# A change to a kernel

A Trainium2 kernel in Tile. Each change is traced through the code before it is run; then its result is given, and at the end why.

## The inputs

From the reference program:

~~~python
kernel_name = 'mk_adaln_d2_jaxref_r8_9d8ab7'
~~~

The reference program's inputs, by name, type and shape:

~~~text
L0_attn_x: float32 [8, 512, 128]
L0_attn_ln1_w: float32 [128]
L0_attn_ln1_b: float32 [128]
L0_attn_ln2_w: float32 [128]
L0_attn_ln2_b: float32 [128]
L0_attn_q_w: float32 [128, 128]
L0_attn_q_b: float32 [128]
L0_attn_k_w: float32 [128, 128]
L0_attn_k_b: float32 [128]
L0_attn_v_w: float32 [128, 128]
L0_attn_v_b: float32 [128]
L0_attn_o_w: float32 [128, 128]
L0_attn_o_b: float32 [128]
L0_attn_in_proj_w: float32 [128, 512]
L0_attn_conv_w: float32 [256, 4]
L0_attn_conv_b: float32 [256]
L0_attn_x_proj_w: float32 [256, 40]
L0_attn_dt_w: float32 [8, 256]
L0_attn_dt_b: float32 [256]
L0_attn_A_log: float32 [256, 16]
L0_attn_D_param: float32 [256]
L0_attn_ssm_out_w: float32 [256, 128]
L0_attn_mix_weight: float32 [128]
L0_attn_ffn_w1: float32 [128, 512]
L0_attn_ffn_b1: float32 [512]
L0_attn_ffn_w2: float32 [512, 128]
L0_attn_ffn_b2: float32 [128]
L0_ffn_Wr1: float32 [128, 32]
L0_ffn_br1: float32 [32]
L0_ffn_Wr2: float32 [32, 8]
L0_ffn_br2: float32 [8]
L0_ffn_Ws1: float32 [128, 512]
L0_ffn_bs1: float32 [512]
L0_ffn_Ws2: float32 [512, 128]
L0_ffn_bs2: float32 [128]
L0_ffn_We1: float32 [8, 128, 512]
L0_ffn_be1: float32 [8, 512]
L0_ffn_We2: float32 [8, 512, 128]
L0_ffn_be2: float32 [8, 128]
L0_c: float32 [8, 128]
L0_wmod: float32 [128, 768]
L1_attn_Wq: float32 [128, 128]
L1_attn_bq: float32 [128]
L1_attn_Wk: float32 [128, 128]
L1_attn_bk: float32 [128]
L1_attn_Wv: float32 [128, 128]
L1_attn_bv: float32 [128]
L1_ffn_W_r: float32 [128, 128]
L1_ffn_W_k: float32 [128, 128]
L1_ffn_W_v: float32 [128, 128]
L1_ffn_mu_r: float32 [128]
L1_ffn_mu_k: float32 [128]
L1_c: float32 [8, 128]
L1_wmod: float32 [128, 768]
~~~

## The kernel

This version passes the check below. Parts that the changes do not touch are left out, as marked.

~~~python
from contextlib import ExitStack
from itertools import chain
import concourse.bass as bass
import concourse.tile as tile
from concourse import mybir
from concourse._compat import with_exitstack
F32 = mybir.dt.float32
BF16 = mybir.dt.bfloat16
U32 = mybir.dt.uint32
AF = mybir.ActivationFunctionType
ALU = mybir.AluOpType
AX = mybir.AxisListType
PSUM = bass.MemoryType.PSUM
DRAM = bass.MemoryType.DRAM
P = 128
NB = 8
T = 512
NTT = T // P
C = 128
NH, HD = 16, 8
NG = NH // 4
HV = HD + 1
DI, DS, DC, DR = 256, 16, 4, 8
NDI = DI // P
NE = 8
FF = 512
NFF = FF // P
H1, D1 = 8, 16
PADS = 65 - NB
NEG = -1.0e30
EPS = 1e-5
MIX, REST, SECOND = range(3)
_VEC = [
# ... lines 34 to 38 left out
_WA = [
# ... lines 40 to 42 left out
_WB = [("qkv", 3 * C), ("r", C), ("k", C), ("v", C)]
_ROW = [("v_b", NH * HV), ("br2", NE), ("qkv_b", 3 * C)]
_CONST = [
    ("ident", P), ("centre", P), ("mean", 1), ("den", 4), ("iota", NE),
]
_MASK = [("mask", P), ("maskT", P)]
def _cols(spec):
    at, out = 0, {}
    for name, n in spec:
        out[name] = (at, at + n)
        at += n
    return out, at
VEC, NVEC = _cols(_VEC)
WA, NWA = _cols(_WA)
WB, NWB = _cols(_WB)
ROW, NROW = _cols(_ROW)
CST, NCST = _cols(_CONST)
MSK, NMSK = _cols(_MASK)
@with_exitstack
# ... lines 62 to 78 left out
):
    nc = tc.nc
    const = ctx.enter_context(tc.tile_pool(name="const", bufs=1))
    pmm = ctx.enter_context(tc.tile_pool(name="pmm", bufs=3, space=PSUM))
    dram = ctx.enter_context(tc.tile_pool(name="dram", bufs=2, space=DRAM))
    io = ctx.enter_context(tc.tile_pool(name="io", bufs=1))
    lnp = ctx.enter_context(tc.tile_pool(name="lnp", bufs=1))
    cst_sb = const.tile([P, NCST], F32, name="cst_sb")
    nc.sync.dma_start(out=cst_sb, in_=cst)
    vec_sb = const.tile([P, NVEC], F32, name="vec_sb")
    nc.scalar.dma_start(out=vec_sb, in_=vec)
    wa_sb = const.tile([P, NWA], F32, name="wa_sb")
    nc.scalar.dma_start(out=wa_sb, in_=wa)
    dtw_sb = const.tile([DR, DI], F32, name="dtw_sb")
    nc.gpsimd.dma_start(out=dtw_sb, in_=dtw)
    wr2_sb = const.tile([32, NE], F32, name="wr2_sb")
    nc.gpsimd.dma_start(out=wr2_sb, in_=wr2)
    row_sb = const.tile([P, NROW], F32, name="row_sb")
    nc.gpsimd.dma_start(out=row_sb, in_=row.partition_broadcast(P))
    def cv(name, j=0, n=1):
        a, _ = VEC[name]
        return vec_sb[:, a + j : a + j + n]
    def cw(name):
        a, b = WA[name]
        return wa_sb[:, a:b]
    def cc(name):
        a, b = CST[name]
        return cst_sb[:, a:b]
    def crow(name):
        a, b = ROW[name]
        return row_sb[:, a:b]
# ... lines 110 to 114 left out
    ident_b = const.tile([P, P], BF16, name="ident_b")
    nc.vector.tensor_copy(ident_b, ident)
    masks_b = const.tile([P, NMSK], BF16, name="masks_b")
    mask_b, maskT_b = (masks_b[:, a:b] for a, b in (MSK["mask"], MSK["maskT"]))
    own = const.tile([P, 10 + NG + NDI * DS + NB], F32, name="own")
# ... lines 120 to 125 left out
    xT = const.tile([P, NB, T], F32, name="xT")
    def mm_tile(name):
        return pmm.tile([P, 512], F32, tag="mm", name=name)
    mods = []
    with tc.tile_pool(name="modp", bufs=1) as modp:
        msk_sb = modp.tile([P, NMSK], F32, name="msk_sb")
        nc.gpsimd.dma_start(out=msk_sb, in_=msk)
        nc.vector.tensor_copy(masks_b, msk_sb)
        for l in range(2):
            wm = modp.tile([P, 6, C], F32, name=f"wm{l}")
            nc.sync.dma_start(out=wm, in_=wmod[l].rearrange("p (j c) -> p j c", j=6))
            ct = modp.tile([P, NB], F32, name=f"ct{l}")
            nc.sync.dma_start(out=ct, in_=cT[l])
            st = modp.tile([P, NB], F32, name=f"st{l}")
# ... lines 140 to 145 left out
            md = const.tile([P, 6, NB], F32, name=f"mod{l}")
# ... lines 147 to 149 left out
            for j in (2, 5):
                sg = modp.tile([P, NB], F32, name=f"sg{l}_{j}")
                nc.vector.tensor_scalar(sg, md[:, j, :], 0.0, 2.0, ALU.is_ge, ALU.mult)
                ab = modp.tile([P, NB], F32, name=f"ab{l}_{j}")
# ... lines 154 to 159 left out
    def mod(l, j, b):
        return mods[l][:, j, b : b + 1]
# ... lines 162 to 172 left out
    def weave(*parts):
        live = []
        for k, (pieces, whole, begin, end) in enumerate(parts):
            live.append([begin, k, iter(pieces), (end - begin) / whole])
        while live:
            part = min(live)
            cost = next(part[2], None)
            if cost is None:
                live.remove(part)
            else:
                part[0] += cost * part[3]
    marks = []
    def mark(ins):
        marks[:] = [ins.ins]
    def paced(pieces):
        pieces, cost = iter(pieces), 0.0
        while cost is not None:
            if marks:
                with tc.issue_after(marks[0]):
                    cost = next(pieces, None)
            else:
                cost = next(pieces, None)
            if cost is not None:
                yield cost
    def alone(*parts):
        for _ in chain(*parts):
            pass
    def normalised(src, name, lane, cost=0.9, n=T, ring=mm_tile, wait=0.0):
        mps = ring(f"{name}_m")[:, :n]
        to = mps if len(src.shape) == 2 else mps.rearrange("p (a b) -> p a b", a=src.shape[1])
        nc.tensor.matmul(to, lhsT=centre, rhs=src, start=True, stop=True)
        yield cost
        sq = lnp.tile([P, T], F32, tag=f"ln_s{lane}", name=f"{name}_s")
        nc.scalar.activation(sq[:, :n], mps, AF.Square)
        d = lnp.tile([P, T], F32, tag=f"ln_d{lane}", name=f"{name}_d")[:, :n]
        nc.scalar.copy(d, mps)
        yield cost
        vps = ring(f"{name}_v")
        blocks = [(k, min(k, n - P)) for k in range(0, n, P)]
        for j, (_, lo) in enumerate(blocks):
            nc.tensor.matmul(
                vps[:, j : j + 1],
                lhsT=sq[:, lo : lo + P],
                rhs=mean_w,
                start=True,
                stop=True,
            )
        sd = lnp.tile([P, NTT], F32, tag=f"ln_r{lane}", name=f"{name}_r")
        nj = len(blocks)
        nc.vector.tensor_scalar(sd[:, :nj], vps[:, :nj], EPS, None, ALU.add)
        nc.gpsimd.tensor_tensor(sd[:, :nj], sd[:, :nj], mhalf[:, :nj], ALU.pow)
        yield cost + wait
        rps = ring(f"{name}_rb")
        for j, (k, lo) in enumerate(blocks):
            nc.tensor.matmul(
                rps[:, k : lo + P],
                lhsT=sd[:, j : j + 1].to_broadcast([P, P]),
                rhs=ident[:, k - lo :],
                start=True,
                stop=True,
            )
        nc.vector.tensor_mul(d, d, rps[:, :n])
        yield cost
        return d
    def layernorm(dst, src, scale, bias, name, lane, cost=0.9, n=T, ring=mm_tile, wait=0.0):
        d = yield from normalised(src, name, lane, cost, n, ring, wait)
        nc.scalar.activation(dst, d, AF.Identity, bias=bias, scale=scale)
        yield cost
    U = T // NB
    NQ = NB // 2
    wb_sb = const.tile([P, NWB], F32, name="wb_sb")
    at2 = []
    def cwb(name):
        lo, hi = WB[name]
        return wb_sb[:, lo:hi]
    def half(k):
        return slice(U * k, U * k + U)
    def attention2(s, at):
        hT = at.tile([P, 2, T], F32, tag="pr", name=f"hT{s}", bufs=2)[:, 0, :]
        yield from layernorm(hT, xT[:, s, :], mod(1, 1, s), mod(1, 0, s), f"lnc{s}", SECOND)
        kv = at.tile([P, NB, 2, C], F32, tag="kv", name=f"kv{s}", bufs=1)
        q = at.tile([P, NQ, C], F32, tag="q2", name=f"q2_{s}", bufs=1)
        bias = crow("qkv_b").unsqueeze(1)
        for i0 in range(0, NB, 2):
            ps = mm_tile(f"kv{s}_{i0}")
            for i in range(2):
                for k in range(2):
                    nc.tensor.matmul(
                        ps[half(k), 2 * C * i : 2 * C * (i + 1)],
                        lhsT=hT[:, (i0 + i) * U : (i0 + i + 1) * U],
                        rhs=cwb("qkv")[:, C:],
                        start=True,
                        stop=True,
                    )
            nc.vector.tensor_add(
                kv[:, i0 : i0 + 2, :, :].rearrange("p i k c -> p i (k c)"),
                ps.rearrange("p (i c) -> p i c", i=2),
                bias[:, :, C:].to_broadcast([P, 2, 2 * C]),
            )
            yield 0.9
        ps = mm_tile(f"q2{s}")
        for i in range(NQ):
            for k in range(2):
                nc.tensor.matmul(
                    ps[half(k), C * i : C * (i + 1)],
                    lhsT=hT[:, (NQ * k + i) * U : (NQ * k + i + 1) * U],
                    rhs=cwb("qkv")[:, :C],
                    start=True,
                    stop=True,
                )
        nc.vector.tensor_add(
            q, ps.rearrange("p (i c) -> p i c", i=NQ), bias[:, :, :C].to_broadcast([P, NQ, C])
        )
        yield 0.9
        yield from paced(attended(s, at, q, kv))
    def attended(s, at, q, kv):
        sc = at.tile([P, NQ, NB, H1], F32, tag="sc", name=f"sc{s}", bufs=1)
        def summed(last):
            i, pr = last
            nc.vector.tensor_reduce(
                sc[:, i, :, :].rearrange("p j h -> p (j h)"),
                pr.rearrange("p j (h d) -> p (j h) d", d=D1),
                AX.X,
                ALU.add,
            )
        last = None
        for i in range(NQ):
            pr = at.tile([P, NB, C], F32, tag="pr", name=f"pr{s}_{i}", bufs=2)
# ... lines 301 to 303 left out
            if last:
                summed(last)
            last = i, pr
            yield 1.6
        summed(last)
        scale = float(D1) ** -0.5
        s3 = [P, NQ, NB, H1]
        mx = at.tile([P, NQ, H1], F32, tag="mx", name=f"mx{s}", bufs=1)
        nc.vector.tensor_reduce(mx, sc.rearrange("p i j h -> p i h j"), AX.X, ALU.max)
        nc.vector.tensor_scalar(mx, mx, 0.0, None, ALU.max)
        nc.vector.tensor_sub(sc, sc, mx.unsqueeze(2).to_broadcast(s3))
        yield 1.6
        nc.scalar.activation(sc, sc, AF.Exp, scale=scale)
        nc.scalar.activation(mx, mx, AF.Exp, scale=-scale)
        sm = at.tile([P, NQ, H1], F32, tag="sm", name=f"sm{s}", bufs=1)
        nc.vector.tensor_reduce(sm, sc.rearrange("p i j h -> p i h j"), AX.X, ALU.add)
        nc.vector.scalar_tensor_tensor(
            sm, mx, float(PADS), sm, op0=ALU.mult, op1=ALU.add
        )
        nc.vector.reciprocal(sm, sm)
        nc.vector.tensor_mul(sc, sc, sm.unsqueeze(2).to_broadcast(s3))
        ao = at.tile([P, NQ, C], F32, tag="ao", name=f"ao1_{s}", bufs=1)
        def gathered(last):
            i, pr = last
            nc.vector.tensor_reduce(ao[:, i, :], pr.rearrange("p j c -> p c j"), AX.X, ALU.add)
        last = None
        for i in range(NQ):
            pr = at.tile([P, NB, C], F32, tag="pr", name=f"pv{s}_{i}", bufs=2)
# ... lines 332 to 340 left out
            yield 1.6
        gathered(last)
        if s == NB - 1:
            at2.append(ao)
            return
        kept = dram.tile([NB, U, C], F32, tag=f"ao{s}", name=f"kept{s}", bufs=1)
# ... lines 347 to 351 left out
    def load_x(b):
        xin = io.tile([P, NTT, C], F32, tag="xio", name=f"xin{b}")
        nc.sync.dma_start(out=xin, in_=x[b].rearrange("(j p) c -> p j c", p=P))
        ps = mm_tile(f"xT{b}")
        for j in range(NTT):
            nc.tensor.transpose(ps[:, j * P : (j + 1) * P], xin[:, j, :], ident)
        nc.scalar.copy(xT[:, b, :], ps)
    with ExitStack() as l0:
        banks = l0.enter_context(ExitStack())
        psc = banks.enter_context(tc.tile_pool(name="psc", bufs=2, space=PSUM))
        pacc = banks.enter_context(tc.tile_pool(name="pacc", bufs=1, space=PSUM))
        act = l0.enter_context(tc.tile_pool(name="act", bufs=1))
        ssm = l0.enter_context(tc.tile_pool(name="ssm", bufs=2))
        wk = l0.enter_context(tc.tile_pool(name="wk", bufs=2))
        a2 = l0.enter_context(tc.tile_pool(name="a2", bufs=2))
        mpad = const.tile([P, NTT, 4, 32], F32, name="mpad")
        nc.gpsimd.memset(mpad, 0.0)
        def quadrant(i):
            return slice(32 * i, 32 * i + 32)
        def attention(b):
            h, xn = ready[b]
            va = act.tile([P, NTT, NH * HV + 32 - HV], F32, tag="va", name=f"va{b}", bufs=2)
# ... lines 374 to 391 left out
            def projections(g):
                ps = mm_tile(f"q{b}_{g}")
                nc.tensor.matmul(
                    ps, lhsT=cw("q")[:, g * P : (g + 1) * P], rhs=xn, start=True, stop=True
                )
                qT = act.tile([P, T], F32, tag="qT", name=f"qT{b}_{g}", bufs=2)
                nc.scalar.activation(qT, ps, AF.Identity, bias=qb_s[:, g : g + 1], scale=qscale)
                yield 0.9
                ps = mm_tile(f"k{b}_{g}")
                nc.tensor.matmul(
                    ps, lhsT=cw("k")[:, g * P : (g + 1) * P], rhs=xn, start=True, stop=True
                )
                kT = act.tile([P, T], F32, tag="kT", name=f"kT{b}_{g}", bufs=2)
                nc.scalar.activation(kT, ps, AF.Identity, bias=cv("k_b", g))
                qTs[g], kTs[g] = qT, kT
                yield 0.9
            def products(name, mask, parts):
                tiles = [
                    psc.tile([P, 2, 512], F32, tag="sc", name=f"{name}_{pr}") for pr in range(2)
                ]
                for c0, n, d, lhs, rhs in parts:
                    for i in range(4):
                        nc.tensor.matmul(
                            tiles[i // 2][:, i % 2, c0 : c0 + n],
                            lhsT=lhs[quadrant(i)],
                            rhs=rhs[quadrant(i)],
                            start=True,
                            stop=False,
                        )
                    for i in range(4):
                        nc.tensor.matmul(
                            tiles[i // 2][:, i % 2, d : d + P],
                            lhsT=ident_b,
                            rhs=mask,
                            start=False,
                            stop=True,
                        )
                return tiles
            STEPS = ((0, 1), (2,), (3,))
            def maxima(g, step):
                qT, kT = qTs[g], kTs[g]
                parts, c0 = [], 0
                for qi in STEPS[step]:
                    n = (qi + 1) * P
                    parts.append((c0, n, c0 + qi * P, qT[:, qi * P : n], kT[:, :n]))
                    c0 += n
                tiles = products(f"s{b}_{g}_{step}", mask_b, parts)
                for qi, (a, n, _, _, _) in zip(STEPS[step], parts):
                    for pr in range(2):
                        mark(
                            nc.vector.tensor_reduce(
                                mpad[:, qi, 2 * pr : 2 * pr + 2, HD : HD + 1],
                                tiles[pr][:, :, a : a + n],
                                AX.X,
                                ALU.max,
                                negate=True,
                            )
                        )
                yield 0.6 + 0.25 * c0 / P
            def shifts(g):
                ps = mm_tile(f"mT{b}_{g}")
                for qi in range(NTT):
                    nc.tensor.transpose(
                        ps[:, qi * P : (qi + 1) * P],
                        mpad[:, qi, :, :].rearrange("p i d -> p (i d)"),
                        ident,
                    )
                mark(nc.vector.tensor_add(qTs[g], qTs[g], ps))
                avs[g] = pacc.tile([P, T], F32, tag="acc", name=f"av{b}_{g}")
                yield 1.2
            exs = {}
            def exponentials(g, step):
                qT, kT = qTs[g], kTs[g]
                parts, c0 = [], 0
                for qi in reversed(STEPS[len(STEPS) - 1 - step]):
                    kj = NTT - 1 - qi
                    n = T - kj * P
                    parts.append((c0, n, c0, kT[:, kj * P : (kj + 1) * P], qT[:, kj * P :]))
                    c0 += n
                tiles = products(f"e{b}_{g}_{step}", maskT_b, parts)
                ex = []
                for pr in range(2):
                    t = wk.tile([P, 2, T], F32, tag="ex", name=f"ex{b}_{g}_{step}_{pr}")
                    nc.scalar.activation(t[:, :, :c0], tiles[pr][:, :, :c0], AF.Exp)
                    ex.append(t)
                exs[g, step] = ex
                yield 0.6 + 0.25 * c0 / P
            def values(g, step):
                ex, c0 = exs.pop((g, step)), 0
                for qi in reversed(STEPS[len(STEPS) - 1 - step]):
                    kj = NTT - 1 - qi
                    n = T - kj * P
                    for i in range(4):
                        at = (4 * g + i) * HV
                        nc.tensor.matmul(
                            avs[g][quadrant(i), kj * P :],
                            lhsT=va[:, kj, at : at + 32],
                            rhs=ex[i // 2][:, i % 2, c0 : c0 + n],
                            start=(kj == 0),
                            stop=(kj == NTT - 1),
                        )
                    c0 += n
                if step == len(STEPS) - 1:
                    a = act.tile([P, T], F32, tag="at", name=f"at{b}_{g}", bufs=3)
                    nc.scalar.copy(a, avs.pop(g))
                    sums[g] = a
            def projected(g):
                a = sums.pop(g)
                dps = mm_tile(f"den{b}_{g}")
                for j in range(NTT):
                    nc.tensor.matmul(
                        dps[:, 4 * j : 4 * j + 4],
                        lhsT=a[:, j * P : (j + 1) * P],
                        rhs=den_w,
                        start=True,
                        stop=True,
                    )
                rd = wk.tile([P, NTT * 4], F32, tag="rd", name=f"rd{b}_{g}")
                nc.vector.reciprocal(rd, dps[:, : NTT * 4])
                yield 0.9
                rps = mm_tile(f"rb{b}_{g}")
                for j in range(NTT):
                    for i in range(4):
                        nc.tensor.matmul(
                            rps[quadrant(i), j * P : (j + 1) * P],
                            lhsT=rd[:, 4 * j + i : 4 * j + i + 1].to_broadcast([P, 32]),
                            rhs=ident,
                            start=True,
                            stop=True,
                        )
                mark(nc.vector.tensor_mul(a, a, rps))
                yield 0.9
                sums[g] = a
                if g % 2 == 0:
                    return
                ps = mm_tile(f"ao{b}_{g}")
                for k in (g - 1, g):
                    nc.tensor.matmul(
                        ps,
                        lhsT=cw("o")[:, k * C : (k + 1) * C],
                        rhs=sums.pop(k),
                        start=(k == g - 1),
                        stop=(k == g),
                    )
                if g == 1:
                    ao = wk.tile([P, T], F32, tag="th", name=f"ao_sb{b}")
                    nc.scalar.activation(ao, ps, AF.Identity, bias=ob_a, scale=alpha)
                    nc.gpsimd.tensor_add(h, h, ao)
                else:
                    nc.vector.scalar_tensor_tensor(h, ps, alpha, h, op0=ALU.mult, op1=ALU.add)
                yield 1.8
            yield from projections(0)
            for k in range(len(STEPS)):
                yield from maxima(0, k)
            for g in range(NG):
                yield from shifts(g)
                others = chain(
                    projections(g + 1) if g + 1 < NG else (), projected(g - 1) if g else ()
                )
                for k in range(len(STEPS)):
                    yield from exponentials(g, k)
                    next(others, None)
                    if g + 1 < NG and k:
                        alone(maxima(g + 1, k - 1))
                    values(g, k)
                    yield 0.85 + 0.25 * k
                    next(others, None)
                if g + 1 < NG:
                    yield from maxima(g + 1, len(STEPS) - 1)
                alone(others)
            yield from projected(NG - 1)
        def ssm_inputs(b, xn):
            xc, zs = [], []
            for c in range(NDI):
# ... lines 566 to 569 left out
                t = act.tile([P, T], F32, tag=f"xc{c}", name=f"xc{b}_{c}")
# ... lines 571 to 584 left out
            for c in range(NDI):
# ... lines 586 to 593 left out
                t = act.tile([P, T], F32, tag=f"zs{c}", name=f"zs{b}_{c}")
                nc.scalar.activation(t, ps, AF.Silu)
                zs.append(t)
            for c in range(NDI):
                nc.scalar.activation(xc[c], xc[c], AF.Silu)
            yield 1.8
# ... lines 600 to 608 left out
            xd = wk.tile([80, T], F32, tag="xd", name=f"xd_sb{b}", bufs=1)
            nc.scalar.copy(xd, ps[:80, :])
            yield 1.7
            bc = dram.tile([2, DS, T], F32, tag="bc", name=f"bc{b}")
# ... lines 613 to 615 left out
            for c in range(NDI):
# ... lines 617 to 624 left out
                e = wk.tile([P, T], F32, tag="th", name=f"dte{b}_{c}")
                nc.scalar.activation(e, ps, AF.Abs, bias=cv("dt_b", c))
                nc.scalar.activation(e, e, AF.Exp, scale=-1.0)
                u = act.tile([P, T], F32, tag=f"dt{c}", name=f"dtu{b}_{c}")
                nc.scalar.activation(u, ps, AF.Relu, bias=cv("dt_b", c))
                w = act.tile([P, T], F32, tag=f"dtx{c}", name=f"dtw{b}_{c}")
                nc.gpsimd.tensor_scalar(w, e, 1.0, 1.0, ALU.add, ALU.mult)
                yield 0.9
                nc.vector.scalar_tensor_tensor(e, w, -1.0, e, op0=ALU.add, op1=ALU.subtract)
                nc.gpsimd.tensor_sub(u, u, e)
                dt.append(u)
                dtx.append(w)
                yield 0.9
            yield 0.9
# ... lines 639 to 643 left out
        def ssm_scan(b, h, xc, zs, bc, dt, dtx):
            NN = 2
            units = [(n0, c) for n0 in range(0, DS, NN) for c in range(NDI)]
            das, bcs, summed = {}, {}, []
            def decays(n0, c):
                da = ssm.tile([P, NN, T], F32, tag="da", name=f"da{b}_{n0}_{c}", bufs=4)
                for n in range(NN):
                    nc.scalar.activation(
                        da[:, n, :], dt[c], AF.Exp, scale=A_sb[:, c, n0 + n : n0 + n + 1]
                    )
                das[n0, c] = da
            def add(n0, c, hs):
                y = xc[c]
                if n0 == 0:
                    nc.vector.scalar_tensor_tensor(
                        y, y, cv("D", c), hs[:, 0, :], op0=ALU.mult, op1=ALU.add
                    )
                    nc.gpsimd.tensor_add(y, y, hs[:, 1, :])
                else:
                    nc.vector.tensor_add(hs[:, 0, :], hs[:, 0, :], hs[:, 1, :])
                    nc.gpsimd.tensor_add(y, y, hs[:, 0, :])
            decays(*units[0])
            for u, (n0, c) in enumerate(units):
                if c == 0:
                    bcs = [
                        ssm.tile([P, NN, T], F32, tag=f"bc{k}", name=f"bc{b}_{n0}_{k}")
                        for k in range(2)
                    ]
                    for k in range(2):
                        nc.sync.dma_start(
                            out=bcs[k], in_=bc[k, n0 : n0 + NN, :].partition_broadcast(P)
                        )
                if u + 1 < len(units):
                    decays(*units[u + 1])
                da = das.pop((n0, c))
                hs = ssm.tile([P, NN, T], F32, tag="hs", name=f"hs{b}_{n0}_{c}", bufs=3)
                nc.vector.tensor_mul(
                    hs, bcs[0], dtx[c].unsqueeze(1).to_broadcast([P, NN, T])
                )
                yield 0.3
                for n in range(NN):
                    nc.vector.tensor_tensor_scan(
                        hs[:, n, :], da[:, n, :], hs[:, n, :], 0.0, ALU.mult, ALU.add
                    )
                    if n == NN - 1:
                        nc.gpsimd.tensor_mul(hs, hs, bcs[1])
                    yield 0.3
                    if n == 0 and summed:
                        add(*summed.pop())
                        yield 0.15
                summed.append((n0, c, hs))
            add(*summed.pop())
            yield 0.15
            for c in range(NDI):
                nc.gpsimd.tensor_mul(xc[c], xc[c], zs[c])
                yield 0.5
            yield 0.5
# ... lines 701 to 711 left out
        def head(b):
            load_x(b)
            yield 0.5
            h = act.tile([P, T], F32, tag="h", name=f"h{b}", bufs=3)
            yield from layernorm(h, xT[:, b, :], mod(0, 1, b), mod(0, 0, b), f"lna{b}", MIX)
            xn = act.tile([P, T], F32, tag="xn", name=f"xn{b}", bufs=2)
            yield from layernorm(xn, h, cv("ln1_w"), cv("ln1_b"), f"ln1{b}", MIX)
            ready[b] = (h, xn)
        def tail(b, h):
            h2 = wk.tile([P, T], F32, tag="tr", name=f"h2{b}", bufs=1)
            yield from layernorm(h2, h, cv("ln2_w"), cv("ln2_b"), f"ln2{b}", REST, 1.4, wait=1.6)
            hid = []
            for m in range(NFF):
# ... lines 725 to 728 left out
                t = wk.tile([P, T], F32, tag="hid", name=f"hid{b}_{m}", bufs=4)
                nc.scalar.activation(t, ps, AF.Gelu, bias=cv("ffn_b1", m))
                hid.append(t)
            yield 3.4
            ps = mm_tile(f"f2{b}")
# ... lines 734 to 745 left out
            yield 3.4
            hm = act.tile([P, T], F32, tag="hm", name=f"hm{b}")
            yield from layernorm(
                hm, xT[:, b, :], mod(0, 4, b), mod(0, 3, b), f"lnb{b}", REST, 1.4, wait=1.6
            )
            yield from routing(b, hm)
        def routing(b, hm):
            ps = mm_tile(f"r1{b}")
            nc.tensor.matmul(ps[:32, :], lhsT=cw("r1"), rhs=hm, start=True, stop=True)
            r1 = wk.tile([32, T], F32, tag="tr", name=f"r1_sb{b}", bufs=1)
            nc.scalar.activation(r1, ps[:32, :], AF.Relu, bias=cv("br1")[:32])
            yield 0.9
# ... lines 758 to 767 left out
            def wide(t):
                return t.unsqueeze(2).to_broadcast(sh)
            def over(t):
                return t.unsqueeze(1).to_broadcast(sh)
            lg = wk.tile(sh, F32, tag="lg", name=f"lg_sb{b}", bufs=1)
# ... lines 773 to 775 left out
            st = wk.tile([P, 6, NTT], F32, tag="rst", name=f"rst{b}")
            mx, sm, e2, t1, t2 = (st[:, k, :] for k in range(5))
            nc.vector.tensor_reduce(mx, lg, AX.X, ALU.max)
            nc.vector.tensor_sub(lg, lg, wide(mx))
            yield 0.9
            yield 0.9
# ... lines 782 to 785 left out
            top = wk.tile(sh, F32, tag="top", name=f"top{b}", bufs=1)
            ti = wk.tile(sh, U32, tag="ti", name=f"ti{b}", bufs=1)
            for j in range(NTT):
                nc.vector.max(top[:, j, :], lg[:, j, :])
                nc.vector.max_index(ti[:, j, :], top[:, j, :], lg[:, j, :])
            tf = wk.tile(sh, F32, tag="tf", name=f"tf{b}", bufs=1)
            nc.vector.tensor_copy(tf, ti)
            nc.vector.tensor_sub(e2, top[:, :, 1], top[:, :, 0])
            for _ in range(4):
                yield 0.9
# ... lines 796 to 799 left out
            we = wk.tile(sh, F32, tag="we", name=f"we{b}")
# ... lines 801 to 806 left out
        def dispatch(b, we):
            ps = mm_tile(f"wT{b}")
            for j in range(NTT):
                nc.tensor.transpose(ps[:NE, j * P : (j + 1) * P], we[:, j, :], ident)
            wT = wk.tile([NE, T], F32, tag="tr", name=f"wT_sb{b}", bufs=1)
            nc.scalar.copy(wT, ps[:NE, :])
            wd = dram.tile([NE, T], F32, tag="wd", name=f"wd{b}")
            nc.sync.dma_start(out=wd, in_=wT)
            return wd
        def experts(b, hm, we):
            acc = wk.tile([P, T], F32, tag="moe", name=f"moe{b}", bufs=1)
            wd = None
            for e in range(NE + 1):
                we1 = wk.tile([P, FF], F32, tag="we1", name=f"we1{b}_{e}")
                nc.sync.dma_start(out=we1, in_=w1[:, e, :])
                we2 = wk.tile([P, NFF, C], F32, tag="we2", name=f"we2{b}_{e}")
                nc.sync.dma_start(out=we2, in_=w2[:, e, :, :])
                hid = []
                for m in range(NFF):
# ... lines 826 to 829 left out
                    t = wk.tile([P, T], F32, tag="hid", name=f"eh{b}_{e}_{m}", bufs=4)
                    nc.scalar.activation(t, ps, AF.Silu, bias=cv("b1", e * NFF + m))
                    hid.append(t)
                yield 3.4
                if e == 1:
                    wd = dispatch(b, we)
                    yield 0.5
                if e:
                    wb = wk.tile([P, T], F32, tag="wb", name=f"wb{b}_{e}")
# ... lines 839 to 848 left out
                if e:
# ... lines 850 to 852 left out
                    nc.gpsimd.tensor_add(acc, acc, wb)
                else:
                    nc.vector.tensor_scalar(acc, ps, cv("b2", 0), None, ALU.add)
                yield 3.4
# ... lines 857 to 861 left out
        def finish(b, h):
            yield from tail(b, h)
            yield from experts(b, *routed.pop(b))
        def some(pieces, n):
            for _ in range(n):
                cost = next(pieces, None)
                if cost is None:
                    break
                yield cost
        def after(b):
            yield from ssm_inputs(b, ready[b][1])
        BEGUN = 7
        ahead = attention(0)
        alone(head(0), after(0), some(ahead, BEGUN))
        with tc.manual_schedule(engines={mybir.EngineType.PE, mybir.EngineType.Activation, mybir.EngineType.DVE}):
            behind = None
            for b in range(NB):
                h = ready[b][0]
                parts = [(ahead, 42.7, 0.0, 1.0)]
                parts.append((paced(ssm_scan(b, h, *inputs.pop(b))), 19.3, 0.0, 0.83))
                if b + 1 < NB:
                    parts.append((head(b + 1), 9.5, 0.1, 0.55))
                if b >= 2:
                    parts.append((attention2(b - 2, a2), 23.4, 0.0, 1.0))
                if b + 1 < NB:
                    parts.append((after(b + 1), 8.0, 0.8, 0.97))
                    ahead = attention(b + 1)
                    parts.append((some(ahead, BEGUN), 7.3, 0.85, 1.0))
                if behind:
                    parts.append((behind, 91.5, 0.0, 1.0))
                weave(*parts)
                behind = finish(b, h)
            banks.close()
            pl1 = l0.enter_context(tc.tile_pool(name="pl1", bufs=5, space=PSUM))
            def l1_tile(name):
                return pl1.tile([P, 512], F32, tag="mm", name=name)
            LAST = NB - 1
            def halves_of(pool, tag, name, bufs):
                t = pool.tile([P, 2, T], F32, tag=tag, name=name, bufs=bufs)
                return t[:, 0, :], t[:, 1, :]
            def kept2(name):
                t = wk.tile([P, 2, T], F32, tag="ex", name=name)
                return t.rearrange("p k t -> p (k t)").rearrange("p (i k u) -> p i k u", k=2, u=U)
            now, past = kept2("now"), kept2("past")
            x7, x0 = (
                act.tile([P, T], F32, tag=f"xc{k}", name=f"xz{k}").rearrange(
# ... lines 908 to 914 left out
            def eights(i):
                return xT[:, i, :].rearrange("p (u s) -> p s u", s=NB)
            def rows(t):
                return t.rearrange("(u s) c -> u s c", s=NB)
# ... lines 919 to 940 left out
            def stored(name, r, n, o, outs):
                ps = l1_tile(f"oT{name}")
                for j in range(n):
                    nc.tensor.transpose(
                        ps[:, j * P : (j + 1) * P], r[:, j * P : (j + 1) * P], ident
                    )
                nc.scalar.copy(o[:, :n, :], ps[:, : n * P].rearrange("p (j c) -> p j c", c=C))
                for k in range(2):
                    nc.sync.dma_start(out=outs[k], in_=o[half(k), :n, :])
            def late(tag, name):
                return act.tile([P, T], F32, tag=tag, name=name)
            def fetched(i0):
                two = halves_of(ssm, "bc0", f"ai{i0}", 2)
                for i, ai in zip((i0, i0 + 1), two):
                    ai = ai.rearrange("p (j c) -> p j c", c=C)
                    for s in range(LAST):
                        nc.sync.dma_start(out=ai[half(s % 2), s // 2, :], in_=at2[s][i])
                    fetch[i] = ai
            fetch = {}
            def mixing(i, lane):
                N = LAST * U
                M = N - U
# ... lines 963 to 995 left out
            def pair(i, lanes):
                both = [mixing(i + k, lanes[k]) for k in range(2)]
                for k in range(2):
                    yield next(both[k])
                if i + 2 < NB:
                    fetched(i + 2)
                while both:
                    for m in both[:]:
                        cost = next(m, None)
                        if cost is None:
                            both.remove(m)
                        else:
                            yield cost
            def through(sp):
                yield from attention2(sp, a2)
                fetched(0)
            SHARE = 4
            weave(
                (behind, 91.5, 0.0, 1.0),
# ... lines 1015 to 1019 left out
            def wide(j):
                return mods[1][:, j, :].unsqueeze(2).to_broadcast([P, NB, U])
# ... lines 1022 to 1025 left out
                def queries(t):
                    return t.rearrange("p (k j) u -> p j k u", k=2)
# ... lines 1028 to 1044 left out
                def flat(t):
                    return t[:, four].rearrange("p i k u -> p (i k u)")
# ... lines 1047 to 1075 left out
def _pad_heads(w, n=32):
    import numpy as np
    out = np.zeros(w.shape[:-1] + (NH, n), w.dtype)
    out[..., :HD] = w.reshape(w.shape[:-1] + (NH, HD))
    return out.reshape(w.shape[:-1] + (NH * n,))
def _columns(v):
    return v.reshape(-1, P).T
def _rows(w):
    return w.reshape(-1, P, w.shape[-1]).transpose(1, 0, 2).reshape(P, -1)
def _constants():
    import numpy as np
    c = np.zeros((P, NCST), np.float32)
    def put(name, a):
        lo, hi = CST[name]
        c[: a.shape[0], lo:hi] = a
    at = np.arange(P)
# ... lines 1092 to 1095 left out
    put("iota", np.tile(np.arange(NE), (P, 1)))
    return c
def _masks():
    import numpy as np
    at = np.arange(P)
    m = np.where(at[None, :] > at[:, None], NEG, 0.0).astype(np.float32)
    return np.concatenate([m, m.T], axis=1)
def _laid_out(g):
    import numpy as np
    def cat(spec, parts):
        out = np.concatenate([parts[name] for name, _ in spec], axis=1)
        assert out.shape[1] == sum(n for _, n in spec)
        return np.ascontiguousarray(out)
# ... lines 1109 to 1165 left out
def kernel(**inputs):
# ... lines 1167 to 1173 left out
    for name, a in laid.items():
        arrays[f"in_{name}_dram"] = a
        args.append(
            nc.dram_tensor(
# ... lines 1178 to 1180 left out
    args.append(nc.dram_tensor("out_0_dram", (NB, T, C), F32, kind="ExternalOutput").ap())
# ... lines 1182 to 1186 left out
~~~

## The check

Each version is built for the chip and then run in the instruction-level simulator with its race detector on. The run must end, and the outputs must be finite and agree with the reference within bounds. A version can fail by a data race, a semaphore race, a deadlock, NaN or inf, wrong values, a read of memory that it has not written, or a refusal by the build. The simulator fills memory that was never written with NaN and refuses most reads of bytes that still belong to an earlier tile. Tile gives a tile its slot at its first write; tiles of one tag take their slots in the order in which the code first writes them, while other ready work may be reordered; a deadlock over slots is found when the kernel is built.

## Change 1, to the kernel above

~~~diff
--- before.py
+++ after.py
@@ -58,6 +58,12 @@
 ROW, NROW = _cols(_ROW)
 CST, NCST = _cols(_CONST)
 MSK, NMSK = _cols(_MASK)
+class Step(float):
+    def __new__(cls, cost, lag=0.0, pe=None):
+        self = super().__new__(cls, cost)
+        self.lag, self.pe = lag, cost if pe is None else pe
+        return self
+SOON = 0.015
 @with_exitstack
 def kernel_body(
     ctx: ExitStack,
@@ -173,14 +179,17 @@
     def weave(*parts):
         live = []
         for k, (pieces, whole, begin, end) in enumerate(parts):
-            live.append([begin, k, iter(pieces), (end - begin) / whole])
+            live.append([begin, k, iter(pieces), (end - begin) / whole, 0.0])
+        now = 0.0
         while live:
-            part = min(live)
+            part = min(live, key=lambda p: (p[0] + SOON * max(0.0, p[4] - now), p[1]))
             cost = next(part[2], None)
             if cost is None:
                 live.remove(part)
-            else:
-                part[0] += cost * part[3]
+                continue
+            part[0] += cost * part[3]
+            now += getattr(cost, "pe", cost)
+            part[4] = now + getattr(cost, "lag", 0.0)
     marks = []
     def mark(ins):
         marks[:] = [ins.ins]
@@ -201,12 +210,12 @@
         mps = ring(f"{name}_m")[:, :n]
         to = mps if len(src.shape) == 2 else mps.rearrange("p (a b) -> p a b", a=src.shape[1])
         nc.tensor.matmul(to, lhsT=centre, rhs=src, start=True, stop=True)
-        yield cost
+        yield Step(0.2, 1.0, 0.9)
         sq = lnp.tile([P, T], F32, tag=f"ln_s{lane}", name=f"{name}_s")
         nc.scalar.activation(sq[:, :n], mps, AF.Square)
         d = lnp.tile([P, T], F32, tag=f"ln_d{lane}", name=f"{name}_d")[:, :n]
         nc.scalar.copy(d, mps)
-        yield cost
+        yield Step(2 * cost - 0.2, 1.8, 0.0)
         vps = ring(f"{name}_v")
         blocks = [(k, min(k, n - P)) for k in range(0, n, P)]
         for j, (_, lo) in enumerate(blocks):
@@ -221,7 +230,7 @@
         nj = len(blocks)
         nc.vector.tensor_scalar(sd[:, :nj], vps[:, :nj], EPS, None, ALU.add)
         nc.gpsimd.tensor_tensor(sd[:, :nj], sd[:, :nj], mhalf[:, :nj], ALU.pow)
-        yield cost + wait
+        yield Step(cost + wait, 5.0, 0.9)
         rps = ring(f"{name}_rb")
         for j, (k, lo) in enumerate(blocks):
             nc.tensor.matmul(
@@ -232,12 +241,12 @@
                 stop=True,
             )
         nc.vector.tensor_mul(d, d, rps[:, :n])
-        yield cost
+        yield Step(cost, 1.6, 0.9)
         return d
     def layernorm(dst, src, scale, bias, name, lane, cost=0.9, n=T, ring=mm_tile, wait=0.0):
         d = yield from normalised(src, name, lane, cost, n, ring, wait)
         nc.scalar.activation(dst, d, AF.Identity, bias=bias, scale=scale)
-        yield cost
+        yield Step(cost, 1.3, 0.0)
     U = T // NB
     NQ = NB // 2
     wb_sb = const.tile([P, NWB], F32, name="wb_sb")
@@ -269,7 +278,7 @@
                 ps.rearrange("p (i c) -> p i c", i=2),
                 bias[:, :, C:].to_broadcast([P, 2, 2 * C]),
             )
-            yield 0.9
+            yield Step(0.9, 0.8)
         ps = mm_tile(f"q2{s}")
         for i in range(NQ):
             for k in range(2):
@@ -283,7 +292,7 @@
         nc.vector.tensor_add(
             q, ps.rearrange("p (i c) -> p i c", i=NQ), bias[:, :, :C].to_broadcast([P, NQ, C])
         )
-        yield 0.9
+        yield Step(0.9, 3.0)
         yield from paced(attended(s, at, q, kv))
     def attended(s, at, q, kv):
         sc = at.tile([P, NQ, NB, H1], F32, tag="sc", name=f"sc{s}", bufs=1)
@@ -304,7 +313,7 @@
             if last:
                 summed(last)
             last = i, pr
-            yield 1.6
+            yield Step(1.6, 5.0, 0.0)
         summed(last)
         scale = float(D1) ** -0.5
         s3 = [P, NQ, NB, H1]
@@ -312,7 +321,7 @@
         nc.vector.tensor_reduce(mx, sc.rearrange("p i j h -> p i h j"), AX.X, ALU.max)
         nc.vector.tensor_scalar(mx, mx, 0.0, None, ALU.max)
         nc.vector.tensor_sub(sc, sc, mx.unsqueeze(2).to_broadcast(s3))
-        yield 1.6
+        yield Step(1.6, 4.0, 0.0)
         nc.scalar.activation(sc, sc, AF.Exp, scale=scale)
         nc.scalar.activation(mx, mx, AF.Exp, scale=-scale)
         sm = at.tile([P, NQ, H1], F32, tag="sm", name=f"sm{s}", bufs=1)
@@ -338,7 +347,7 @@
             if last:
                 gathered(last)
             last = i, pr
-            yield 1.6
+            yield Step(1.6, 5.0, 0.0)
         gathered(last)
         if s == NB - 1:
             at2.append(ao)
@@ -404,7 +413,7 @@
                 kT = act.tile([P, T], F32, tag="kT", name=f"kT{b}_{g}", bufs=2)
                 nc.scalar.activation(kT, ps, AF.Identity, bias=cv("k_b", g))
                 qTs[g], kTs[g] = qT, kT
-                yield 0.9
+                yield Step(0.9, 1.6)
             def products(name, mask, parts):
                 tiles = [
                     psc.tile([P, 2, 512], F32, tag="sc", name=f"{name}_{pr}") for pr in range(2)
@@ -428,7 +437,7 @@
                         )
                 return tiles
             STEPS = ((0, 1), (2,), (3,))
-            def maxima(g, step):
+            def maxima(g, step, lag=0.0):
                 qT, kT = qTs[g], kTs[g]
                 parts, c0 = [], 0
                 for qi in STEPS[step]:
@@ -447,7 +456,7 @@
                                 negate=True,
                             )
                         )
-                yield 0.6 + 0.25 * c0 / P
+                yield Step(0.6 + 0.25 * c0 / P, 2.2 + lag)
             def shifts(g):
                 ps = mm_tile(f"mT{b}_{g}")
                 for qi in range(NTT):
@@ -458,9 +467,9 @@
                     )
                 mark(nc.vector.tensor_add(qTs[g], qTs[g], ps))
                 avs[g] = pacc.tile([P, T], F32, tag="acc", name=f"av{b}_{g}")
-                yield 1.2
+                yield Step(1.2, 3.0, 0.5)
             exs = {}
-            def exponentials(g, step):
+            def exponentials(g, step, lag):
                 qT, kT = qTs[g], kTs[g]
                 parts, c0 = [], 0
                 for qi in reversed(STEPS[len(STEPS) - 1 - step]):
@@ -475,7 +484,7 @@
                     nc.scalar.activation(t[:, :, :c0], tiles[pr][:, :, :c0], AF.Exp)
                     ex.append(t)
                 exs[g, step] = ex
-                yield 0.6 + 0.25 * c0 / P
+                yield Step(0.6 + 0.25 * c0 / P, lag)
             def values(g, step):
                 ex, c0 = exs.pop((g, step)), 0
                 for qi in reversed(STEPS[len(STEPS) - 1 - step]):
@@ -508,7 +517,7 @@
                     )
                 rd = wk.tile([P, NTT * 4], F32, tag="rd", name=f"rd{b}_{g}")
                 nc.vector.reciprocal(rd, dps[:, : NTT * 4])
-                yield 0.9
+                yield Step(0.9, 2.2)
                 rps = mm_tile(f"rb{b}_{g}")
                 for j in range(NTT):
                     for i in range(4):
@@ -520,7 +529,7 @@
                             stop=True,
                         )
                 mark(nc.vector.tensor_mul(a, a, rps))
-                yield 0.9
+                yield Step(0.9, 2.2)
                 sums[g] = a
                 if g % 2 == 0:
                     return
@@ -540,6 +549,10 @@
                 else:
                     nc.vector.scalar_tensor_tensor(h, ps, alpha, h, op0=ALU.mult, op1=ALU.add)
                 yield 1.8
+            def one(pieces, lag=0.0):
+                for cost in pieces:
+                    yield Step(cost, max(lag, getattr(cost, "lag", 0.0)))
+                    break
             yield from projections(0)
             for k in range(len(STEPS)):
                 yield from maxima(0, k)
@@ -548,17 +561,20 @@
                 others = chain(
                     projections(g + 1) if g + 1 < NG else (), projected(g - 1) if g else ()
                 )
+                more = 2 * (g + 1 < NG) + (g > 0) * (2 + (g - 1) % 2)
                 for k in range(len(STEPS)):
-                    yield from exponentials(g, k)
-                    next(others, None)
-                    if g + 1 < NG and k:
-                        alone(maxima(g + 1, k - 1))
+                    follows = g + 1 < NG and k
+                    yield from exponentials(g, k, 0.0 if follows or more else 3.2)
+                    yield from one(others, 0.0 if follows else 2.4)
+                    more = max(0, more - 2)
+                    if follows:
+                        yield from maxima(g + 1, k - 1)
                     values(g, k)
-                    yield 0.85 + 0.25 * k
-                    next(others, None)
+                    yield Step(0.85 + 0.25 * k)
+                    yield from one(others, 0.5)
                 if g + 1 < NG:
-                    yield from maxima(g + 1, len(STEPS) - 1)
-                alone(others)
+                    yield from maxima(g + 1, len(STEPS) - 1, 0.8)
+                yield from others
             yield from projected(NG - 1)
         def ssm_inputs(b, xn):
             xc, zs = [], []
@@ -596,7 +612,7 @@
                 zs.append(t)
             for c in range(NDI):
                 nc.scalar.activation(xc[c], xc[c], AF.Silu)
-            yield 1.8
+            yield Step(1.8, 3.2)
             ps = mm_tile(f"xd{b}")
             for c in range(NDI):
                 nc.tensor.matmul(
@@ -608,7 +624,7 @@
                 )
             xd = wk.tile([80, T], F32, tag="xd", name=f"xd_sb{b}", bufs=1)
             nc.scalar.copy(xd, ps[:80, :])
-            yield 1.7
+            yield Step(1.7, 1.5)
             bc = dram.tile([2, DS, T], F32, tag="bc", name=f"bc{b}")
             nc.sync.dma_start(out=bc[0], in_=xd[32 : 32 + DS, :])
             nc.sync.dma_start(out=bc[1], in_=xd[64 : 64 + DS, :])
@@ -629,13 +645,13 @@
                 nc.scalar.activation(u, ps, AF.Relu, bias=cv("dt_b", c))
                 w = act.tile([P, T], F32, tag=f"dtx{c}", name=f"dtw{b}_{c}")
                 nc.gpsimd.tensor_scalar(w, e, 1.0, 1.0, ALU.add, ALU.mult)
-                yield 0.9
+                yield Step(0.9, 2.5)
                 nc.vector.scalar_tensor_tensor(e, w, -1.0, e, op0=ALU.add, op1=ALU.subtract)
                 nc.gpsimd.tensor_sub(u, u, e)
                 dt.append(u)
                 dtx.append(w)
-                yield 0.9
-            yield 0.9
+                yield Step(0.9, 0.0, 0.0)
+            yield Step(0.9, 0.0, 0.0)
             for c in range(NDI):
                 nc.scalar.activation(dtx[c], dtx[c], AF.Ln)
                 nc.gpsimd.tensor_add(dt[c], dt[c], dtx[c])
@@ -680,24 +696,24 @@
                 nc.vector.tensor_mul(
                     hs, bcs[0], dtx[c].unsqueeze(1).to_broadcast([P, NN, T])
                 )
-                yield 0.3
+                yield Step(0.3, 0.0, 0.0)
                 for n in range(NN):
                     nc.vector.tensor_tensor_scan(
                         hs[:, n, :], da[:, n, :], hs[:, n, :], 0.0, ALU.mult, ALU.add
                     )
                     if n == NN - 1:
                         nc.gpsimd.tensor_mul(hs, hs, bcs[1])
-                    yield 0.3
-                    if n == 0 and summed:
+                    yield Step(0.3, 0.0, 0.0)
+                    if n == NN - 1 and summed:
                         add(*summed.pop())
-                        yield 0.15
+                        yield Step(0.15, 0.0, 0.0)
                 summed.append((n0, c, hs))
             add(*summed.pop())
-            yield 0.15
+            yield Step(0.15, 0.0, 0.0)
             for c in range(NDI):
                 nc.gpsimd.tensor_mul(xc[c], xc[c], zs[c])
-                yield 0.5
-            yield 0.5
+                yield Step(0.5, 0.0, 0.0)
+            yield Step(0.5, 0.0, 0.0)
             ps = mm_tile(f"so{b}")
             for c in range(NDI):
                 nc.tensor.matmul(
@@ -711,7 +727,7 @@
             yield 1.0
         def head(b):
             load_x(b)
-            yield 0.5
+            yield Step(0.5, 1.5)
             h = act.tile([P, T], F32, tag="h", name=f"h{b}", bufs=3)
             yield from layernorm(h, xT[:, b, :], mod(0, 1, b), mod(0, 0, b), f"lna{b}", MIX)
             xn = act.tile([P, T], F32, tag="xn", name=f"xn{b}", bufs=2)
@@ -729,7 +745,7 @@
                 t = wk.tile([P, T], F32, tag="hid", name=f"hid{b}_{m}", bufs=4)
                 nc.scalar.activation(t, ps, AF.Gelu, bias=cv("ffn_b1", m))
                 hid.append(t)
-            yield 3.4
+            yield Step(3.4, 2.5)
             ps = mm_tile(f"f2{b}")
             for m in range(NFF):
                 nc.tensor.matmul(
@@ -743,7 +759,7 @@
             nc.vector.scalar_tensor_tensor(
                 xT[:, b, :], h, mod(0, 2, b), xT[:, b, :], op0=ALU.mult, op1=ALU.add
             )
-            yield 3.4
+            yield Step(3.4, 2.5)
             hm = act.tile([P, T], F32, tag="hm", name=f"hm{b}")
             yield from layernorm(
                 hm, xT[:, b, :], mod(0, 4, b), mod(0, 3, b), f"lnb{b}", REST, 1.4, wait=1.6
@@ -754,7 +770,7 @@
             nc.tensor.matmul(ps[:32, :], lhsT=cw("r1"), rhs=hm, start=True, stop=True)
             r1 = wk.tile([32, T], F32, tag="tr", name=f"r1_sb{b}", bufs=1)
             nc.scalar.activation(r1, ps[:32, :], AF.Relu, bias=cv("br1")[:32])
-            yield 0.9
+            yield Step(0.9, 1.4)
             ps = mm_tile(f"lg{b}")
             for j in range(NTT):
                 nc.tensor.matmul(
@@ -777,8 +793,7 @@
             mx, sm, e2, t1, t2 = (st[:, k, :] for k in range(5))
             nc.vector.tensor_reduce(mx, lg, AX.X, ALU.max)
             nc.vector.tensor_sub(lg, lg, wide(mx))
-            yield 0.9
-            yield 0.9
+            yield Step(1.8, 1.5, 0.4)
             nc.scalar.activation(lg, lg, AF.Exp)
             nc.vector.tensor_reduce(sm, lg, AX.X, ALU.add)
             nc.vector.reciprocal(sm, sm)
@@ -792,7 +807,7 @@
             nc.vector.tensor_copy(tf, ti)
             nc.vector.tensor_sub(e2, top[:, :, 1], top[:, :, 0])
             for _ in range(4):
-                yield 0.9
+                yield Step(0.9, 0.0, 0.0)
             nc.scalar.activation(e2, e2, AF.Exp, scale=0.5)
             nc.vector.tensor_scalar(t1, e2, 1.0, None, ALU.add)
             nc.vector.reciprocal(t1, t1)
@@ -830,7 +845,7 @@
                     t = wk.tile([P, T], F32, tag="hid", name=f"eh{b}_{e}_{m}", bufs=4)
                     nc.scalar.activation(t, ps, AF.Silu, bias=cv("b1", e * NFF + m))
                     hid.append(t)
-                yield 3.4
+                yield Step(3.4, 2.6)
                 if e == 1:
                     wd = dispatch(b, we)
                     yield 0.5
@@ -853,7 +868,7 @@
                     nc.gpsimd.tensor_add(acc, acc, wb)
                 else:
                     nc.vector.tensor_scalar(acc, ps, cv("b2", 0), None, ALU.add)
-                yield 3.4
+                yield Step(3.4, 0.8)
             nc.vector.scalar_tensor_tensor(
                 xT[:, b, :], acc, mod(0, 5, b), xT[:, b, :], op0=ALU.mult, op1=ALU.add
             )
~~~

### Trace

1. The diff, hunk by hunk.
 - `Step` and `SOON`: Python only, a float carrying `lag` and `pe`.
 - `weave`: the selection key gains `SOON * max(0, p[4] - now)`; the key still advances by `cost * part[3]`.
 - `normalised`, `layernorm`: costs 0.2 and `2 * cost - 0.2` replace two of `cost`; no operand changes.
 - `attention2`, `attended`: lags and `pe` only.
 - `projections`, `shifts`, `exponentials`, `projected`: lags; `maxima` and `exponentials` gain a parameter.
 - `one`, `more`, `follows` are new. `next(others, None)`, `alone(maxima(...))` and `alone(others)` become yields. This affects when tags `qT`, `kT`, `sc`, `ex`, `acc`, `mm` and the tile `mpad` are reached.
 - `ssm_inputs`: lags. `ssm_scan`: `add` moves from n == 0 to n == NN-1. `head`, `tail`, `experts`: lags. `routing`: two 0.9 yields merge into 1.8.

2. `Step` arithmetic. `super().__new__(cls, cost)` gives a float, so `cost * part[3]` works. In `paced`, `cost` starts at 0.0 and the loop ends only at None; a `Step` of zero is not None. `getattr(cost, "pe", cost)` covers plain floats. `min` with a key ending in distinct `p[1]` has no ties. No Python failure.

3. Does moving `add` in the scan overrun `hs` (bufs=3)? For unit u, `hs` of u is written, both scans run, the Pool multiply by `bcs[1]` is issued, then `add` consumes unit u-1. At most two `hs` tiles are live, below three. The multiply of u does not touch the tile of u-1. `y = xc[c]` still receives the units in order, with n0 == 0 first. `bcs` has two slots per tag, and reassignment at c == 0 follows the last multiply of the old pair. This place holds.

4. The layernorm split: 0.2 + (2·cost − 0.2) equals 2·cost, so the total is unchanged. `head` is 0.5 + 2·4.5 = 9.5 as before, matching its whole of 9.5. It ends near key 0.55, before `after(b + 1)` at 0.8, so `ready[b + 1]` exists. Lag moves the choice by at most 0.015·5 = 0.075, which does not bridge 0.25.

5. What is the total of `attention` now, against its whole of 42.7? Before: maxima 1.35+1.35+1.6 = 4.3, projections 1.8; four groups of shifts 1.2, exponentials 4.3, values 3.3 give 35.2; three final maxima 4.8; `projected(3)` 3.6. That is 49.7, less the 6.1 of it that the prefix takes, giving 43.6, so 42.7 nearly fitted. Pieces taken by `next(others, None)` and `alone(...)` were not charged. Now they are: maxima 3·2.7 = 8.1, projections 3·1.8 = 5.4, `projected` 1.8+3.6+1.8 = 7.2. The new remainder is about 64, yet `parts = [(ahead, 42.7, 0.0, 1.0)]` is untouched. Attention reaches key 1.0 about two thirds through and ends near 1.5.

6. What else assumes attention(b) is nearly done? `parts.append((some(ahead, BEGUN), 7.3, 0.85, 1.0))` starts attention(b+1) at 0.85. In the old weave, 6.4 of the declared cost remained there: the tail of g = 3, after `shifts(3)`. Lines 374 to 391 of attention are left out; a small yield there would shift what follows by about 0.02.

7. Position of attention(0) at key 0.85, cost 36.3, counted from `exponentials(0, 0)`: g = 0 ends at 13.7. g = 1 ends at 30.4. In g = 2, shifts to 31.6, `exponentials(2, 0)` to 33.2, first piece of `projections(3)` to 34.1, values to 34.95, second piece to 35.85, `exponentials(2, 1)` to 37.2, `projected(1)` to 38.1, `maxima(3, 0)` to 39.45, values to 40.55, `projected(1)` to 41.45. `exponentials(2, 2)` is issued only when the key is 41.45/42.7 = 0.971.

8. Attention(1)'s prefix runs at 0.15/7.3 = 0.0205 per unit. `projections(0)` is issued at about 0.85 and 0.87, and `maxima(0, 0)` at about 0.89. Adding 0.02 for an unseen yield and 0.024 for the lag of 1.6 gives about 0.93, still before 0.971.

9. Slots of `qT` (bufs=2), in first-write order: q0_2, q0_3, q1_0. The tile of q1_0 needs the slot of q0_2. That tile is still read by `exponentials(2, 2)`, through `qT[:, kj * P :]` in `products`. The same holds for `kT`.

10. Can the schedule escape by running `exponentials(2, 2)` early? The block has `tc.manual_schedule(engines={PE, Activation, DVE})`, so by name its order on these engines is the code's. PE meets `maxima(0, 0)` of b = 1, which waits for the ScalarE write of q1_0. That write waits for the slot, whose release needs `exponentials(2, 2)`, later on PE. Even apart from PE order, both calls take `psc` tag `sc` with bufs=2, and one tag is first written in code order. The maxima tiles of b = 1 come first and cannot be written without q1_0, so the sc tiles of `exponentials(2, 2)` wait behind them. The circle closes on slots alone.

11. Correction to a narrow reading of step 7: lag also delays attention(0). Its steps here carry lags of 0 to 3.0, which push its pieces later, never earlier, so the overlap only widens.

12. Remaining places. `mpad` is one const tile; b = 1's maxima would write its columns before `shifts(3)` of b = 0 reads them, near 48.9. That would mix shift values but lies behind the cycle. Inside one attention, `maxima` yielded between `exponentials` and `values` keeps no `sc` tile across a yield, and `ex` holds its two tiles until `values`; that alone is sound. `acc` (bufs=1) is first written in `values`. The `routing` merge changes only pacing.

13. Weighing: the slot cycle on `qT`/`kT` is met in the first weave (b = 0) and is found at build, ahead of the `mpad` mixing, which needs a run. The estimate rests on costs printed in the code; the margin is about 0.04 to 0.08 of the key. The forecast is a deadlock over slots.

Verdict before the run: it deadlocks (chance of passing: 8 in 100).

### Result

The version deadlocked.

~~~text
DeadlockException: Deadlock detected!
Tile we10_2_1827 (needed by I-1828, InstDMACopy from kernel.py::836) is waiting for a slot of tag 'we1' of pool 'wk' (bufs=2); all of that tag's slots are held by we10_0_1667, we10_1_1744.
Tile we20_2_1829 (needed by I-1830, InstDMACopy from kernel.py::838) is waiting for a slot of tag 'we2' of pool 'wk' (bufs=2); all of that tag's slots are held by we20_0_1669, we20_1_1746.
Tile va2_2214 (needed by I-2215, InstMemset from kernel.py::383) is waiting for a slot of tag 'va' of pool 'act' (bufs=2); all of that tag's slots are held by va0_294, va1_950.
Tile xin3_2719 (needed by I-2720, InstDMACopy from kernel.py::363) is waiting for a slot of tag 'xio' of pool 'io' (bufs=1); all of that tag's slots are held by xin2_1381.
Tile qT1_0_976 (needed by I-977, InstActivation from kernel.py::407) is waiting for a slot of tag 'qT' of pool 'act' (bufs=2); all of that tag's slots are held by qT0_2_666, qT0_3_923.
Tile den0_1_987 (needed by I-988, InstMatmult from kernel.py::511) is waiting for a slot of tag 'mm' of pool 'pmm' (bufs=3); all of that tag's slots are held by k1_0_983, q1_0_974, xd1_978.
If the tiles on a line above must be live at the same time, raise bufs= for their tag or give some of them another tag.
  line 1197, in kernel: with tile.TileContext(nc) as tc:
~~~

## Trying a fix

Steps 5 and 9 found it: `qT1_0_976`, needed by I-977, waits while `qT0_2_666` and `qT0_3_923` hold tag `qT`. The newly charged 8.1 + 5.4 + 7.2 = 20.7 must enter the stale whole: 42.7 becomes 63.4. The other printed wholes retain their totals.

~~~diff
--- before.py
+++ after.py
@@ -893,5 +893,5 @@
             for b in range(NB):
                 h = ready[b][0]
-                parts = [(ahead, 42.7, 0.0, 1.0)]
+                parts = [(ahead, 63.4, 0.0, 1.0)]
                 parts.append((paced(ssm_scan(b, h, *inputs.pop(b))), 19.3, 0.0, 0.83))
                 if b + 1 < NB:
~~~

With whole 63.4, `exponentials(2, 2)` is issued near 0.67 and `shifts(3)` near 0.79. A lag of 3.0 adds at most 0.045, so both precede 0.85, closing the `qT`/`kT` cycle and protecting `mpad`. No slot is added. The risks are the left-out yields and the final weave, where new lags reorder pieces; three layernorm lanes can each hold an `mm` tile, though for a shorter key span than before. Chance of passing: 85 in 100.

The patched version passed the check.

The run confirms the cure in the simulator; the patched version was not run on a chip. Only the declared cost of `ahead` changes, from 42.7 to 63.4, so attention again nears its end at key 1.0. No order is forced and every other line of the change stays. The overlap of group 2 with the next prefix goes. The sum 20.7 comes from printed yields; the left-out ones are still uncounted.

## Why change 1 failed

`weave` places a piece at its part's `begin` plus its accumulated cost times `(end - begin) / whole`; the lag term of the change can move it a little further. Before the change, pieces drained by `next(others, None)` and `alone(...)` added nothing, so 42.7 nearly matched the charged sum of about 43.6, and only g = 3 remained when the next prefix began at 0.85. The deciding rule, from the code: with two slots, the last access to one of the two held tiles (here the older, `qT0_2`) must be able to run while the next block's first write waits. Ordering that access first ensures it, provided the other slots needed up to it, the `mm` ring's included, can still come free. Here it could not run: ScalarE stood at the write of `qT1_0`, the three `mm` tiles `q1_0`, `k1_0` and `xd1` waited for ScalarE, and TensorE stood at `den0_1`, which needed one of their slots, ahead of `exponentials(2, 2)`.

On a chip. The build stops while the instructions are being ordered, so no program exists and nothing reaches a chip.

The trace in hindsight. The forecast of the trace was right. Steps 5 and 9 decided it.
Step 10 is false in "PE meets `maxima(0, 0)` of b = 1": TensorE stops earlier, at `den0_1`, before that maxima. The trace missed the three held `mm` slots, which the message lists.
Steps 7 and 8 rest on a guess about left-out attention lines, as to where seven pieces end.
Step 12's `mpad` mixing also belongs to the failing order, though it changes only shift values, which numerator and denominator share. The patched version avoids it too: `shifts(3)` falls near 0.79, before 0.85.

To carry over. When generator pieces that were drained silently become yields in a hand-paced weave, re-add each part's total against its declared `whole`, then check that the last reader of every shared slot still precedes the next block's first writer, or at least never has to wait for it. Include the PSUM ring in that check, not only the SBUF tags.
